# A change to a kernel

A Trainium2 kernel in raw Bass. Each change is traced through the code before it is run; then its result is given, and at the end why.

## The inputs

The reference program's inputs, by name, type and shape:

~~~text
x: float32 [8, 512, 256]
ctx_1024: float32 [8, 512, 256]
L0_attn_ln1_w: float32 [256]
L0_attn_ln1_b: float32 [256]
L0_attn_Wq: float32 [256, 256]
L0_attn_Wk: float32 [256, 256]
L0_attn_Wv: float32 [256, 256]
L0_attn_Wg: float32 [256, 256]
L0_attn_Wgk1: float32 [256, 16]
L0_attn_Wgk2: float32 [16, 256]
L0_attn_bgk2: float32 [256]
L0_attn_rms_w: float32 [64]
L0_attn_Wo: float32 [256, 256]
L0_attn_ln2_w: float32 [256]
L0_attn_ln2_b: float32 [256]
L0_attn_W1: float32 [256, 768]
L0_attn_b1: float32 [768]
L0_attn_W2: float32 [768, 256]
L0_attn_b2: float32 [256]
L0_xattn_wq_w: float32 [256, 256]
L0_xattn_wq_b: float32 [256]
L0_xattn_wk_w: float32 [256, 256]
L0_xattn_wk_b: float32 [256]
L0_xattn_wv_w: float32 [256, 256]
L0_xattn_wv_b: float32 [256]
L0_xattn_wo_w: float32 [256, 256]
L0_xattn_wo_b: float32 [256]
L0_ffn_gate_w: float32 [9, 256]
L0_ffn_dyn_gate_w: float32 [8, 128, 256]
L0_ffn_dyn_up_w: float32 [8, 128, 256]
L0_ffn_dyn_down_w: float32 [8, 256, 128]
L0_ffn_sh_gate_w: float32 [1, 512, 256]
L0_ffn_sh_up_w: float32 [1, 512, 256]
L0_ffn_sh_down_w: float32 [1, 256, 512]
L1_attn_norm_w: float32 [256]
L1_attn_in_proj_w: float32 [1288, 256]
L1_attn_conv_w: float32 [512, 4]
L1_attn_conv_b: float32 [512]
L1_attn_A_log: float32 [8]
L1_attn_D: float32 [8]
L1_attn_dt_bias: float32 [8]
L1_attn_out_proj_w: float32 [256, 512]
L1_xattn_T_field: float32 [32, 32, 16, 16]
L1_xattn_Wq_w: float32 [256, 256]
L1_xattn_Wq_b: float32 [256]
L1_xattn_Wo_w: float32 [256, 256]
L1_xattn_Wo_b: float32 [256]
L1_xattn_proj_w: float32 [24, 64]
L1_xattn_proj_b: float32 [24]
L1_xattn_geo_w: float32 [4]
L1_xattn_temperature: float32 []
L1_ffn_w_gate: int32 [768, 256]
L1_ffn_w_up: int32 [768, 256]
L1_ffn_w_down: int32 [256, 768]
~~~

## The kernel

This version passes the check below. Parts that the changes do not touch are left out, as marked.

~~~python
from contextlib import ExitStack
import concourse.bass as bass
from concourse import mybir
F32 = mybir.dt.float32
F32R = mybir.dt.float32r
I32 = mybir.dt.int32
U32 = mybir.dt.uint32
ALU = mybir.AluOpType
ACT = mybir.ActivationFunctionType
AX = mybir.AxisListType.X
PI = 3.141592653589793
TURN_HI = 6.28125
TURN_LO = 2 * PI - TURN_HI
ROUND = 12582912.0
P = 128
B, T, D = 8, 512, 256
NT = T // P
DC = D // P
# ... lines 19 to 21 left out
NE, TOPK, CAP, TOP_P, JITTER = 8, 4, 640, 0.75, 0.1
SHF = 4
MH, MN = 8, 128
MF = 4
SUB = 32
NSUB = P // SUB
HID = 768
HF = HID // P
# ... lines 30 to 32 left out
def f3(v, c):
    return v.rearrange("p (c n) -> p c n", c=c)
def flat(v):
    return v.rearrange("p a n -> p (a n)")
def over(v, n):
    return v.unsqueeze(2).to_broadcast([v.shape[0], v.shape[1], n])
def times(v, n):
    return v.unsqueeze(1).to_broadcast([v.shape[0], n, v.shape[1]])
# ... lines 41 to 62 left out
class Stage:
    def __init__(self, nc, ctx, label, psum, pool, rings=None):
        self.nc, self.ctx, self.label, self.psum = nc, ctx, label, psum
        self.pool, self.sems, self.place = pool, {}, {}
        self.rings = rings or {"short": psum[0:REGIONS], "long": psum[REGIONS:]}
# ... lines 68 to 71 left out
    def sb(self, name, shape, dt=F32):
        return self.ctx.enter_context(self.nc.sbuf_tensor(f"{self.label}_{name}", [P] + shape, dt))
    def sem(self, name):
        if name not in self.sems:
            self.sems[name] = self.pool.take(f"{self.label}_{name}", name.startswith(self.alone))
        return self.sems[name]
    def claim(self, name, ring="short"):
        n, i = divmod(self.turn[ring], len(self.rings[ring]))
        self.turn[ring] += 1
        self.place[name] = (ring, i, n)
        if n:
            self.nc.tensor.wait_ge(self.emptying(name), n)
        return self.region(name)
    def region(self, name):
        ring, i, _ = self.place[name]
        return self.rings[ring][i]
    def filling(self, name):
        return self.ring_sems.sem("psum_full_{}{}".format(*self.place[name]))
    def emptying(self, name):
        return self.ring_sems.sem("psum_free_{}{}".format(*self.place[name]))
    def full(self, name):
        return self.filling(name), self.place[name][2] + 1
    def emptied(self, name):
        return self.emptying(name), self.place[name][2] + 1
# ... lines 96 to 103 left out
def feature_major(st, name, w, col, rhs, tiles=2, m=P, kc=DC):
    o = st.claim(name)
    for i in range(tiles):
        for c in range(kc):
            last = st.nc.tensor.matmul(o[0:m, i, :], w[:, c, col + i * P:col + i * P + m], rhs[:, c, :],
                                       start=c == 0, stop=c == kc - 1)
    last.then_inc(st.filling(name), 1)
def token_major(st, name, lhs, w, kc=DC, base=0):
    o = flat(st.claim(name)[:])
    for t in range(NT):
        for c in range(kc):
            last = st.nc.tensor.matmul(o[:, t * D:t * D + D], lhs[:, base + c, t * P:t * P + P], w[:, base + c, :],
                                       start=c == 0, stop=c == kc - 1)
    last.then_inc(st.filling(name), 1)
class Norm:
    def __init__(self, st, s):
        self.st, self.s = st, s
# ... lines 121 to 129 left out
        nc, st, s = self.st.nc, self.st, self.s
# ... lines 131 to 147 left out
    def apply(self, dve, src, dst, rms=False):
        nc, st, s = self.st.nc, self.st, self.s
        dve.wait_ge(st.sem(f"rstd{s}"), self.asked)
        for t in range(NT):
            if rms:
                last = nc.vector.tensor_scalar(dst[:, t, :], src[:, t, :], self.rstd[:, t:t + 1], None, ALU.mult)
            else:
                last = nc.vector.tensor_scalar(dst[:, t, :], src[:, t, :], self.mv[:, t, 0:1],
                                               self.rstd[:, t:t + 1], ALU.subtract, ALU.mult)
        return last
    def gpsimd(self, pool, nth, neg_half, eps):
        nc, st, s = self.st.nc, self.st, self.s
# ... lines 160 to 173 left out
def copy_xT(st, act, name, xT, w=None, bias=None):
    act.wait_ge(*st.full(name))
    o = st.region(name)
    for c in range(DC):
        if w is None:
            last = st.nc.scalar.activation(xT[:, c, :], o[:, c, :], ACT.Copy)
        else:
            last = st.nc.scalar.activation(xT[:, c, :], o[:, c, :], ACT.Identity, scale=w[:, c:c + 1],
                                           bias=0.0 if bias is None else bias[:, c:c + 1])
    last.then_inc(st.emptying(name), 1)
def gla_layer(nc, A, K, psum, x_in, x_out, weights, SLOTS):
    weights, = weights
    with ExitStack() as ctx:
        st = Stage(nc, ctx, "gla", psum, K["sems"])
        ident, tri = K["ident"], K["tri"]
        wq, wk, wv, wg, wo, wgk1, wgk2, w1, w2 = (weights[n] for n in
                                                  ("Wq", "Wk", "Wv", "Wg", "Wo", "Wgk1", "Wgk2", "W1", "W2"))
        bufs = []
        for s in range(2):
            Z = {}
            for name in ("x", "xn", "res"):
                Z[name] = st.sb(f"{name}{s}", [NT, D])
# ... lines 196 to 199 left out
            Z["q"], Z["sg"], Z["v"] = f3(at(0, 1024), DC), f3(at(4, 1024), DC), f3(at(8, 1024), NT)
            Z["k"] = f3(at(12, 1024), DC)
            Z["L"], Z["z"], Z["E1"], Z["Eq"] = at(16, 1024), at(20, 1024), at(24, 1024), at(28, 1024)
            Z["kp"], o = [], 32 * 256
            for i in range(NSUB):
                n = SUB * (i + 1)
                Z["kp"].append(ar[:, o:o + 8 * n].rearrange("p (a n) -> p a n", a=8))
                o += 8 * n
            Z["lowT"] = Z["kp"][3][:, 0:4, :].rearrange("p a n -> p (a n)")
            Z["kdec"], Z["kdT"] = at(12, 1024), f3(at(20, 1024), DC)
            Z["osb"], Z["osq"], Z["og"] = at(0, 1024), at(12, 1024), f3(at(16, 1024), DC)
            Z["hid"], Z["hid2"] = f3(at(0, 3072), HF), f3(at(12, 3072), HF)
            Z["eT"], Z["eF"], Z["orms"] = st.sb(f"eT{s}", [8]), st.sb(f"eF{s}", [8]), st.sb(f"orms{s}", [16])
            Z["Hs"] = st.sb(f"Hs{s}", [NT - 1, DC, P])
            Z["ats"] = st.sb(f"ats{s}", [2, 2, DC, P])
            Z["qd"] = st.sb("qd0", [2 * DC * T])[:] if s == 0 else K["rooms"][1][:, 2048:2048 + 2 * DC * T]
            Z["qd"] = Z["qd"].rearrange("p (a h n) -> p a h n", h=2, n=SUB)
            bufs.append(Z)
        norms = {n: Norm(st, n) for n in ("first", "second", "last")}
        def order():
            yield "first", 0, 0
            yield "first", 0, 1
            yield "xT", 0, 0
# ... lines 223 to 263 stand in the diff
                yield "xT", c + 1, 0
                yield "o", c, 2
                yield "o", c, 3
                yield "last", b, 2
        work = [(what, b, i) for what, b, i in order() if 0 <= b < B]
        with nc.Block() as block:
            @block.tensor
            def _(pe):
                mm, tr = nc.tensor.matmul, nc.tensor.transpose
                pe.wait_ge(K["made"], 2)
                pe.wait_ge(st.sem("cleared"), REGIONS + 1)
                for what, b, i in work:
# ... lines 276 to 297 left out
                    elif what == "v":
                        token_major(st, f"v{b}", Z["xT"], wv)
                    elif what == "kdT":
                        pe.wait_ge(st.sem("kdec"), b + 1)
                        o = st.claim(f"kdT{b}")
                        for c in range(DC):
                            for t in range(NT):
                                last = tr(o[:, c, t * P:t * P + P], f3(Z["kdec"], 8)[:, c * NT + t, :], ident[:])
                        last.then_inc(st.filling(f"kdT{b}"), 1)
                    elif what == "dh":
# ... lines 308 to 310 left out
                        o = st.claim(f"dh{b}_{i}")
# ... lines 312 to 314 left out
                        last.then_inc(st.filling(f"dh{b}_{i}"), 1)
                    elif what == "scores":
# ... lines 317 to 319 left out
                        for j in range(NSUB):
                            n = SUB * (j + 1)
                            for c in range(DC):
                                last = mm(o[0:n, c, :, j * SUB:j * SUB + SUB], Z["kp"][j][:, c * NT + i, :],
                                          Z["qd"][:, (c * NT + i) * NSUB + j, :, :], start=True, stop=True)
                        last.then_inc(st.filling(f"at{b}_{i}"), 1)
                    elif what == "o":
                        if i == 0:
                            st.claim(f"o{b}", ring="long")
                        else:
                            pe.wait_ge(*st.emptied(f"dh{b}_{i - 1}"))
                        pe.wait_ge(*st.emptied(f"at{b}_{i}"))
                        oo, E1 = flat(st.region(f"o{b}")[:]), f3(Z["E1"], DC)
                        for c in range(DC):
                            if i:
                                mm(oo[:, i * D + c * P:i * D + c * P + P], E1[:, c, i * P:i * P + P],
                                   Z["Hs"][:, i - 1, c, :], start=True, stop=False)
                            for h in (2 * c, 2 * c + 1):
                                last = mm(oo[:, i * D + 64 * h:i * D + 64 * h + 64], Z["ats"][:, i % 2, h % 2, c, :],
                                          Z["v"][:, i, 64 * h:64 * h + 64], start=i == 0, stop=i == 0 or h == 2 * c + 1)
                        last.then_inc(st.sem("o_part") if i < NT - 1 else st.filling(f"o{b}"), 1)
                    elif what == "onT":
                        pe.wait_ge(st.sem("on"), b + 1)
                        transposes(st, pe, f"onT{b}", Z["xn"], ident[:])
                    elif what == "attn":
                        pe.wait_ge(*st.emptied(f"onT{b}"))
                        if b == 0:
                            weights.arrive(pe)
                        token_major(st, f"attn{b}", Z["og"], wo)
                    elif what == "xT2":
                        pe.wait_ge(st.sem("xn2"), b + 1)
                        transposes(st, pe, f"xT2_{b}", Z["xn"], ident[:])
                    elif what == "mlp":
# ... lines 353 to 360 stand in the diff
                    sp.dma_start(bufs[b % 2]["x"][:], tokens(x_in, b)).then_inc(st.sem(f"x_in{b % 2}"), 16)
                load(0)
                weights.load(sp, A)
                load(1)
                K["next_weights"][0].load(sp, A)
                K["later_consts"](sp)
                sp.wait_ge(*K["later_consts_in"])
                for what, b, i in work:
                    if what == "xT2" and b + 2 < B:
                        sp.wait_ge(st.sem("xn2"), b + 1)
                        sp.wait_ge(st.sem("res"), b + 1)
# ... lines 372 to 377 left out
            def _(act):
# ... lines 379 to 382 left out
                act.wait_ge(*K["first_consts_in"])
                for what, b, i in work:
# ... lines 385 to 391 left out
                    elif what == "q":
# ... lines 393 to 395 left out
                        A_(Z["q"], st.region(f"q{b}")[:], ACT.Copy, scale=64 ** -0.5).then_inc(st.emptying(f"q{b}"), 1)
# ... lines 397 to 399 left out
                    elif what == "z":
                        act.wait_ge(*st.full(f"z{b}"))
                        o, z = st.region(f"z{b}"), f3(Z["z"], DC)
# ... lines 403 to 405 left out
                    elif what == "g":
                        act.wait_ge(*st.full(f"g{b}"))
                        A_(Z["sg"], st.region(f"g{b}")[:], ACT.Silu).then_inc(st.emptying(f"g{b}"), 1)
                    elif what == "soft":
                        act.wait_ge(st.sem("z_abs"), b + 1)
                        A_(Z["z"], Z["z"], ACT.Exp, scale=-1.0).then_inc(st.sem("act_step"), 1)
                        act.wait_ge(st.sem("act_step"), nth())
                        A_(Z["z"], Z["z"], ACT.Ln, bias=1.0).then_inc(st.sem("softplus"), 1)
                    elif what == "v":
                        act.wait_ge(*st.full(f"v{b}"))
                        A_(Z["v"], flat(st.region(f"v{b}")[:]).rearrange("p (t n) -> p t n", t=NT), ACT.Copy).then_inc(
# ... lines 417 to 427 stand in the diff
                        A_(Z["osq"], o, ACT.Square).then_inc(st.sem("o_sq"), 1)
                        A_(Z["osb"], o, ACT.Copy).then_inc(st.emptying(f"o{b}"), 1)
                    elif what == "xT2":
                        copy_xT(st, act, f"xT2_{b}", Z["xT"], ln2w, ln2b)
                    elif what == "mlp":
                        act.wait_ge(*st.full(f"mlp{b}_{i}"))
                        o, hid = st.region(f"mlp{b}_{i}"), Z["hid"]
                        A_(hid[:, 2 * i, :], o[:, 0, :], ACT.Identity, bias=b1[:, 2 * i:2 * i + 1])
                        A_(hid[:, 2 * i + 1, :], o[:, 1, :], ACT.Identity, bias=b1[:, 2 * i + 1:2 * i + 2]).then_inc(
                            st.emptying(f"mlp{b}_{i}"), 1)
                    elif what == "leaky":
                        act.wait_ge(st.sem("leaky"), HF // 2 * b + i + 1)
                        h = Z["hid2"][:, 2 * i:2 * i + 2, :]
                        A_(h, h, ACT.Square).then_inc(st.sem("hid"), 1)
            @block.vector
            def _(dve):
                V = nc.vector
                TT, TS, STT = V.tensor_tensor, V.tensor_scalar, V.scalar_tensor_tensor
                nth = counter()
                bgk2, rmsw, resetting = K["bgk2"], K["rms_w"], K["chunk_mask"]
                def step(ins):
                    ins.then_inc(st.sem("dve_step"), 1)
                    dve.wait_ge(st.sem("dve_step"), nth())
                for region in psum:
                    V.memset(region[:], 0.0).then_inc(st.sem("cleared"), 1)
                for what, b, i in work:
                    Z = bufs[b % 2]
                    if what == "first" and i == 0:
# ... lines 456 to 466 stand in the diff
                        if b >= 2:
# ... lines 468 to 508 stand in the diff
                        for h in range(2):
                            rows = slice(64 * h, 64 * h + 64)
                            TT(Z["qd"][rows, :, h, :], Eq[rows, :, :], q[rows, :, :], ALU.mult)
                        TT(Z["E1"], Z["E1"], flat(Z["q"]), ALU.mult).then_inc(st.sem("qdec"), 1)
                    elif what == "kdT":
                        dve.wait_ge(*st.full(f"kdT{b}"))
                        V.tensor_copy(Z["kdT"], st.region(f"kdT{b}")[:]).then_inc(st.emptying(f"kdT{b}"), 1)
                    elif what == "dh":
                        dve.wait_ge(*st.full(f"dh{b}_{i}"))
                        o, Hs, eT = st.region(f"dh{b}_{i}"), Z["Hs"], Z["eT"]
                        for c in range(DC):
# ... lines 520 to 526 left out
                        last.then_inc(st.emptying(f"dh{b}_{i}"), 1)
                        dve.wait_ge(*st.emptied(f"dh{b}_{i}"))
                    elif what == "scores":
# ... lines 530 to 533 left out
                        causal = tri[:].bitcast(U32).unsqueeze(1).unsqueeze(1).to_broadcast([P, 2, DC, P])
# ... lines 535 to 537 left out
                    elif what == "square":
                        dve.wait_ge(st.sem("o_sq"), b + 1)
                        V.tensor_reduce(Z["orms"][:], f3(Z["osq"], 16), AX, ALU.add).then_inc(st.sem("o_ms"), 1)
                    elif what == "normed":
                        dve.wait_ge(st.sem("o_rms"), b + 1)
                        dve.wait_ge(*st.emptied(f"o{b}"))
                        TT(f3(flat(Z["xn"][:]), 16), f3(Z["osb"], 16), over(Z["orms"][:], 64), ALU.mult).then_inc(
# ... lines 545 to 550 left out
                    elif what == "attn":
                        dve.wait_ge(*st.full(f"attn{b}"))
                        dve.wait_ge(st.sem("biased"), b + 1)
                        TT(flat(Z["x"][:]), flat(Z["x"][:]), flat(st.region(f"attn{b}")[:]), ALU.add).then_inc(
# ... lines 555 to 561 left out
                    elif what == "leaky":
                        dve.wait_ge(*st.emptied(f"mlp{b}_{i}"))
                        h = Z["hid"][:, 2 * i:2 * i + 2, :]
                        STT(Z["hid2"][:, 2 * i:2 * i + 2, :], h, 0.01, h, ALU.mult, ALU.max).then_inc(
                            st.sem("leaky"), 1)
                    elif what == "last" and i == 0:
                        dve.wait_ge(*st.full(f"out{b}"))
                        dve.wait_ge(st.sem("res"), b + 1)
                        TT(flat(Z["res"][:]), flat(Z["res"][:]), flat(st.region(f"out{b}")[:]), ALU.add).then_inc(
# ... lines 571 to 575 left out
                        norms["last"].apply(dve, Z["res"], Z["res"]).then_inc(st.sem("x_out"), 1)
            @block.gpsimd
            def _(pool):
                G = nc.gpsimd
                nth, made = counter(), counter()
                def make(ins):
                    ins.then_inc(K["made"], 1)
                    pool.wait_ge(K["made"], made())
# ... lines 584 to 594 left out
                for what, b, i in work:
                    Z = bufs[b % 2]
                    if what == "first" and i == 0:
                        norms["first"].gpsimd(pool, nth, K["neg_half"], 1e-5)
# ... lines 599 to 610 left out
def xattn_layer(nc, A, K, psum, x_in, x_out, weights, SLOTS):
    weights, = weights
    with ExitStack() as ctx:
        st = Stage(nc, ctx, "xattn", psum, K["sems"], {"short": psum[0:REGIONS], "pv": [psum[REGIONS][:, 0, :]],
                                                       "rows": [psum[REGIONS][:, 1, :]]})
# ... lines 616 to 620 left out
        xs = [st.sb(f"x{i}", [NT, D]) for i in range(XS)]
# ... lines 622 to 628 left out
        o_T, attn, attnT = st.sb("o_T", [2, T]), st.sb("attn", [NT, D]), st.sb("attnT", [DC, T])
        recip = st.sb("recip", [NT, 4])
        q_bias, out_bias, v_bias = st.sb("q_bias", [DC]), st.sb("out_bias", [D]), o_T[:, :, 0:P]
        row = st.sb("row", [T], F32R)
        norm = Norm(st, 0)
        def ring(n):
            return n % RING
        def stacked(n):
            return st.sem(f"stack{ring(n)}"), 192 * (n // RING + 1)
# ... lines 638 to 648 left out
        with nc.Block() as block:
            @block.tensor
            def _(pe):
                mm, tr = nc.tensor.matmul, nc.tensor.transpose
                def by_keys(v):
# ... lines 654 to 657 left out
                    for r in range(2):
                        rows = slice(64 * r, 64 * r + 49)
                        last = mm(o[:, r, :], ks[rows, ring(n), a, j * P:j * P + P], qs[rows, ring(n), a, :],
                                  start=True, stop=True)
                    last.then_inc(st.filling(f"k{v}"), 1)
                def by_queries(u):
# ... lines 664 to 667 left out
                    for r in range(2):
                        rows = slice(64 * r, 64 * r + 48)
                        last = mm(o[:, r, :], qs[rows, ring(n), a, t * P:t * P + P], ks[rows, ring(n), a, :],
                                  start=True, stop=True)
                    last.then_inc(st.filling(f"q{u}"), 1)
                def values(p):
                    n, j = divmod(p, NT)
                    b, qd = divmod(n, XQ)
                    if j == 0:
                        st.claim(f"pv{n}", ring="pv")
# ... lines 678 to 689 left out
                def top_rows(n):
                    pe.wait_ge(*st.emptied(f"q{STEPS * n + STEPS - 1}"))
                    o = st.claim(f"top{n}", ring="rows")
# ... lines 693 to 695 left out
                def out_tokens(n):
                    pe.wait_ge(*st.emptied(f"pv{n}"))
                    o = st.claim(f"o{n}", ring="rows")
# ... lines 699 to 702 left out
                for u in steps:
# ... lines 704 to 719 left out
                    if (b := starts(u, KEYS)) is not None:
                        pe.wait_ge(st.sem(f"ctx_in{b % 2}"), 16 * (b // 2 + 1))
                        feature_major(st, f"kp{b}", wk, 0, ctxTs[b % 2])
# ... lines 723 to 727 left out
                    if (b := starts(u, VALUES)) is not None:
                        token_major(st, f"v{b}", ctxTs[b % 2], wv)
                        if b == 0:
                            pe.wait_ge(st.sem("v_bias"), 1)
                            o = st.claim("bias_rows", ring="rows")
                            for c in range(DC):
                                last = mm(o[:, 0:D], v_bias[:, c, :], wo[:, c, :], start=c == 0, stop=c == DC - 1)
# ... lines 735 to 738 left out
                    if (b := ends(u, OUT)) is not None:
                        pe.wait_ge(*st.emptied(f"attnT{b}"))
                        token_major(st, f"out{b}", attnT, wo)
            @block.sync
            def _(sp):
# ... lines 744 to 751 left out
                def stack(n):
# ... lines 753 to 755 left out
                    if qd == 0:
                        sp.wait_ge(*st.emptied(f"kp{b}"))
# ... lines 758 to 779 left out
                for r in range(2):
                    at = 48 + 64 * r
                    sp.dma_start(ks[at:at + 1, :, :, :].rearrange("p i a n -> p (i a) n").bitcast(F32),
                                 row[0:1, :].bitcast(F32).unsqueeze(1).to_broadcast([1, 2 * RING, T])).then_inc(
# ... lines 784 to 800 left out
            def _(act):
                A_ = nc.scalar.activation
                def exps(v):
# ... lines 804 to 811 left out
                    A_(probs[:, p % 3, a, :, :], st.region(f"k{v}")[:], ACT.Exp).then_inc(st.emptying(f"k{v}"), 1)
# ... lines 813 to 821 left out
                for u in steps:
# ... lines 823 to 825 left out
                    if u % STEPS == 1 and STEPS < u <= LAST + 1:
# ... lines 827 to 830 left out
                        A_(mxT[0:4, n % 2, :], st.region(f"top{n}")[0:4, :], ACT.Copy, scale=-1.0).then_inc(
# ... lines 832 to 862 left out
            def _(dve):
# ... lines 864 to 908 left out
                for u in steps:
# ... lines 910 to 918 left out
                    if starts(u, VALUES) == 0:
                        dve.wait_ge(*st.full("bias_rows"))
                        V.tensor_tensor(out_bias[:], st.region("bias_rows")[:, 0:D], K["xwo_b"], ALU.add).then_inc(
                            st.emptying("bias_rows"), 1)
                    if (b := ends(u, OUT)) is not None:
                        x = xs[b % XS]
                        dve.wait_ge(*st.full(f"out{b}"))
                        dve.wait_ge(st.sem("biased"), b + 1)
                        o = st.region(f"out{b}")
                        V.tensor_tensor(flat(x[:]), flat(x[:]), flat(o[:]), ALU.add).then_inc(st.emptying(f"out{b}"), 1)
# ... lines 929 to 934 left out
            def _(pool):
                nth = counter()
                for u in steps:
                    if (b := starts(u, XT)) is not None:
# ... lines 939 to 941 left out
                        nc.gpsimd.tensor_tensor(x[:], x[:], times(out_bias[:], NT), ALU.add).then_inc(
                            st.sem("biased"), 1)
# ... lines 944 to 946 left out
def moe_layer(nc, A, K, psum, x_in, x_out, weights, SLOTS):
    with ExitStack() as both, ExitStack() as ctx:
        weights, next_weights = weights
        banks = [psum[REGIONS][:, i, :] for i in range(2)]
        st = Stage(nc, ctx, "moe", psum, K["sems"], {"short": psum[0:REGIONS], "bank": banks})
        st.alone = ("added", "finished", "gathered")
# ... lines 953 to 956 left out
        sums = nc.dram_tensor("moe_sums", (B * T + CAP, D), F32, kind="Internal").ap()
# ... lines 958 to 981 left out
        after = mamba_program(nc, both, A, K, psum, xs, x_out, next_weights, st)
# ... lines 983 to 1039 left out
        with nc.Block() as block:
            @block.tensor
            def _(pe):
                mm, tr = nc.tensor.matmul, nc.tensor.transpose
                for what, b, i in work:
# ... lines 1045 to 1144 left out
                    elif what == "down":
# ... lines 1146 to 1153 left out
                        mm(o[:, 0:D], he[b % 2][:, T:CAP], wd[:, b, :], start=True, stop=True).then_inc(
# ... lines 1155 to 1170 left out
            def _(act):
                A_ = nc.scalar.activation
                for what, b, i in work:
# ... lines 1174 to 1192 left out
                    elif what == "exp":
                        act.wait_ge(st.sem("expo"), b + 1)
                        v = r[:, 14:18, :, 0:NE].rearrange("p k t e -> p (k t) e") if b == 0 else r[:, 21, :, :]
                        A_(v, v, ACT.Exp).then_inc(st.sem("exped"), 1)
# ... lines 1197 to 1208 left out
                    elif what == "turn_rows":
# ... lines 1210 to 1214 left out
                        A_(xeT[b % 2][:, :, T:CAP], f3(st.region(f"xe_end{b}")[:, 0:2 * P], DC), ACT.Copy).then_inc(
# ... lines 1216 to 1224 left out
            def _(dve):
# ... lines 1226 to 1228 left out
                def step(ins):
                    ins.then_inc(st.sem("dve_step"), 1)
                    dve.wait_ge(st.sem("dve_step"), nth())
# ... lines 1232 to 1235 left out
                scores, left, alive, size, work1, work2 = (tile(i) for i in range(6))
                PICK, KEEP, EXPO, RW, TAKEN, OUT, OPEN = 6, 10, 14, 18, 20, 21, 22
                def routing():
# ... lines 1239 to 1337 left out
                    TT(weight_low, o[:, :, 1, :], table[:, :, 1, :].bitcast(F32), ALU.subtract).then_inc(
# ... lines 1339 to 1470 left out
def mamba_program(nc, ctx, A, K, psum, xs, x_out, weights, before):
    st = Stage(nc, ctx, "mamba", psum, K["sems"])
# ... lines 1473 to 1486 left out
    sums = nc.dram_tensor("mamba_cs", (B, MH * T), F32, kind="Internal").ap()
    first, last_norm = Norm(st, "first"), Norm(st, "last")
# ... lines 1489 to 1539 left out
    mm, tr = nc.tensor.matmul, nc.tensor.transpose
    def tensor(pe, what, b, i):
        Z = of(b)
# ... lines 1543 to 1624 left out
    def sync(sp, what, b, i):
        if what == "csT":
            sp.wait_ge(*st.emptied(f"csT{b}"))
            sp.dma_start(sums[b:b + 1, :].rearrange("a (h n) -> (a h) n", h=MH), csT[0:MH, :]).then_inc(
                st.sem("sums_out"), 16)
            sp.wait_ge(st.sem("sums_out"), 16 * (b + 1))
        elif what == "fetch":
            for hp in (2 * i, 2 * i + 1):
                if b:
                    sp.wait_ge(*st.full(f"y{b - 1}_{i}"))
                sp.dma_start(inter[:, 2 * hp:2 * hp + 2, :].rearrange("p h n -> p (h n)"),
                             sums[b:b + 1, 2 * hp * T:(2 * hp + 2) * T].broadcast_to([P, 2 * T])).then_inc(
# ... lines 1637 to 1643 left out
    A_, act_nth = nc.scalar.activation, counter()
    def scalar(act, what, b, i):
        Z, x = of(b), xs[:, b, :, :]
        if what == "normed":
            if b == 0:
                A_(a_neg[:], K["A_log"], ACT.Exp).then_inc(st.sem("a_exp"), 1)
# ... lines 1650 to 1659 left out
        elif what == "soft":
            act.wait_ge(st.sem("dt_in"), b + 1)
            A_(Z["dts"][:, 1, :], Z["dts"][:, 1, :], ACT.Exp).then_inc(st.sem("act_step"), 1)
# ... lines 1663 to 1683 left out
        elif what == "b":
# ... lines 1685 to 1687 left out
            A_(flat(Z["bt"]), st.region(f"b{b}")[:], ACT.Copy).then_inc(st.emptying(f"b{b}"), 1)
# ... lines 1689 to 1697 left out
        elif what == "csT":
# ... lines 1699 to 1703 left out
            A_(Z["cs"][:, 1:3, :], Z["cs"][:, 1:3, :], ACT.Exp).then_inc(st.sem("dj_out"), 1)
        elif what == "spread":
            two = slice(2 * i, 2 * i + 2)
            act.wait_ge(st.sem("differences"), MF * b + i + 1)
            A_(intra[:, two, :], intra[:, two, :], ACT.Exp).then_inc(st.sem("decay"), 1)
            A_(inter[:, two, P:T], inter[:, two, P:T], ACT.Exp).then_inc(st.sem("decayed"), 1)
# ... lines 1710 to 1715 left out
    V = nc.vector
    TT, TS, STT = V.tensor_tensor, V.tensor_scalar, V.scalar_tensor_tensor
    dve_nth = counter()
    def vector(dve, what, b, i):
        def step(ins):
            ins.then_inc(st.sem("dve_step"), 1)
            dve.wait_ge(st.sem("dve_step"), dve_nth())
        Z, x = of(b), xs[:, b, :, :]
# ... lines 1724 to 1735 left out
        elif what == "steps":
# ... lines 1737 to 1741 left out
            TT(f3(dtA, NT), f3(dt, NT), times(a_neg[:], NT), ALU.mult).then_inc(st.sem("dtA"), 1)
# ... lines 1743 to 1751 left out
        elif what == "cs":
# ... lines 1753 to 1755 left out
            V.tensor_copy(flat(Z["cs"][:, 0:2, :]), o[:, 0:2 * NT * MH]).then_inc(st.emptying(f"cs{b}"), 1)
# ... lines 1757 to 1759 left out
        elif what == "cb":
# ... lines 1761 to 1763 left out
            TT(Z["cbm"], f3(st.region(f"cb{b}"), NT), times(tri[:], NT), ALU.mult).then_inc(
# ... lines 1765 to 1807 left out
        elif what == "masked":
# ... lines 1809 to 1811 left out
            TT(intra[:, two, :], intra[:, two, :], times(flat(Z["cbm"]), 2), ALU.mult).then_inc(
                st.sem("intra"), 1)
            dve.wait_ge(st.sem("decayed"), MF * b + i + 1)
# ... lines 1815 to 1830 left out
        elif what == "out":
            dve.wait_ge(*st.full(f"out{b}"))
            STT(flat(x), flat(x), 2.0, flat(st.region(f"out{b}")[:]), ALU.mult, ALU.add).then_inc(
# ... lines 1834 to 1855 left out
    after = Program(work, tensor, sync, scalar, vector, gpsimd)
    after.stored = (st.sem("stored"), 16 * B)
    return after
def psi_layer(nc, A, K, psum, x_in, x_out, weights, SLOTS):
    weights, = weights
    with ExitStack() as ctx:
        st = Stage(nc, ctx, "psi", psum, K["sems"], {"short": psum[0:REGIONS], "pv": [psum[REGIONS][:, i, :]
                                                                                      for i in range(2)]})
# ... lines 1864 to 1869 left out
        scale, recipT = st.sb("scale", [DC, T]), st.sb("recipT", [P])
# ... lines 1871 to 1885 left out
        scores = K["rooms"][0][:, 1024:1024 + GQ * T].rearrange("p (i n) -> p i n", i=GQ)
        low, sums, recip = st.sb("low", [2, GQ]), st.sb("sums", [2, GQ]), st.sb("recip", [GQ])
# ... lines 1888 to 1960 left out
        with nc.Block() as block:
            @block.tensor
            def _(pe):
                mm, tr = nc.tensor.matmul, nc.tensor.transpose
                for what, b, i in work:
# ... lines 1966 to 2035 left out
                    elif what == "sums":
                        pe.wait_ge(st.sem("recip"), b + 1)
                        tr(st.claim(f"sums{b}")[0:GQ, 0, 0:P], recip[:], ident[:]).then_inc(st.filling(f"sums{b}"), 1)
                    elif what == "spread":
                        pe.wait_ge(*st.emptied(f"sums{b}"))
# ... lines 2041 to 2095 left out
            def _(act):
                A_ = nc.scalar.activation
                for what, b, i in work:
# ... lines 2099 to 2114 left out
                    elif what == "growth":
                        act.wait_ge(st.sem("theta"), b + 1)
                        A_(growth[:], gen[:, :, 16:24], ACT.Exp).then_inc(st.sem("exp_theta"), 1)
# ... lines 2118 to 2133 left out
                    elif what == "score" and i < GQ:
# ... lines 2135 to 2140 left out
                        A_(wedge[:, i % 2, :], wedge[:, i % 2, :], ACT.Sqrt, scale=g_sq[:], bias=g_eps[:]).then_inc(
# ... lines 2142 to 2154 left out
                    elif what == "sums":
                        act.wait_ge(*st.full(f"sums{b}"))
                        if b:
                            act.wait_ge(*st.full(f"spread{b - 1}"))
                        A_(recipT[0:GQ, :], st.region(f"sums{b}")[0:GQ, 0, 0:P], ACT.Copy).then_inc(
                            st.emptying(f"sums{b}"), 1)
                    elif what == "spread":
# ... lines 2162 to 2165 left out
                        A_(scale[:], st.region(f"spread{b}")[:], ACT.Copy).then_inc(st.emptying(f"spread{b}"), 1)
            @block.vector
            def _(dve):
# ... lines 2169 to 2178 left out
                def step(ins):
                    ins.then_inc(st.sem("dve_step"), 1)
                    dve.wait_ge(st.sem("dve_step"), nth())
# ... lines 2182 to 2188 left out
                def products(i, c1, c2):
                    for gs, second in ((qg, z[:, c2, qg, 1:9]), (kg, zk[:, c2, :, 1:9])):
                        first = z[:, c1, gs, 0:8].unsqueeze(2).to_broadcast([P, GQ, 4, 8])
# ... lines 2192 to 2195 left out
                def features_of(b, i):
# ... lines 2197 to 2219 left out
                    elif i == 4:
                        TT(feat[:, :, 36:64], flat_pairs(0), flat_pairs(1), ALU.subtract).then_inc(st.sem("paired"), 1)
# ... lines 2222 to 2232 left out
                def split_of(b, i):
# ... lines 2234 to 2241 left out
                    else:
# ... lines 2243 to 2247 left out
                        TT(tS[:, kg, 17:34], narrow[:, kg, :], high[:, kg, :].bitcast(F32), ALU.subtract).then_inc(
# ... lines 2249 to 2288 left out
                for what, b, i in work:
# ... lines 2290 to 2324 left out
                    elif what == "recip":
                        dve.wait_ge(st.sem("exped"), GH * (b + 1))
                        if b:
                            dve.wait_ge(*st.full(f"sums{b - 1}"))
                        V.reciprocal(recip[:], sums[:, b % 2, :]).then_inc(st.sem("recip"), 1)
                    elif what == "scaled":
# ... lines 2331 to 2333 left out
                        TT(featT[:, i, :], st.region(f"pv{b}_{i}"), scale[:, i, :], ALU.mult).then_inc(
                            st.emptying(f"pv{b}_{i}"), 1)
                    elif what == "residual":
                        x = xs[b % XS]
                        dve.wait_ge(*st.full(f"out{b}"))
                        dve.wait_ge(st.sem("biased"), b + 1)
                        TT(flat(x[:]), flat(x[:]), flat(st.region(f"out{b}")[:]), ALU.add).then_inc(
# ... lines 2341 to 2348 left out
            def _(pool):
                G = nc.gpsimd
                nth = counter()
                def step(ins):
                    ins.then_inc(st.sem("pool_step"), 1)
                    pool.wait_ge(st.sem("pool_step"), nth())
                for what, b, i in work:
                    if what == "xT":
                        x = xs[b % XS]
                        pool.wait_ge(*st.full(f"xT{b}"))
                        G.tensor_tensor(x[:], x[:], times(K["pWo_b"], NT), ALU.add).then_inc(st.sem("biased"), 1)
# ... lines 2360 to 2372 left out
def ffn_layer(nc, A, K, psum, x_in, x_out, weights, SLOTS):
    weights, = weights
    with ExitStack() as ctx:
        st = Stage(nc, ctx, "ffn", psum, K["sems"])
# ... lines 2377 to 2400 left out
        with nc.Block() as block:
# ... lines 2402 to 2440 left out
            def _(act):
# ... lines 2442 to 2446 left out
                A_(w_down[:], w_down[:], ACT.Copy, scale=1.0 / 127.0).then_inc(st.sem("w_down"), 1)
                for what, b, e in work:
                    if what == "xT":
                        act.wait_ge(*st.full(f"xT{b}"))
                        if b >= 2:
                            act.wait_ge(*st.full(f"gu{b - 2}_{HF - 1}"))
                        A_(xhi[:, b % 2, :, :], st.region(f"xT{b}")[:], ACT.Copy).then_inc(st.sem("xhi"), 1)
                    elif what == "hidden":
                        n = HF * b + e
                        act.wait_ge(*st.full(f"gu{b}_{e}"))
                        if n >= 2:
                            act.wait_ge(*st.emptied("gu{}_{}".format(*divmod(n - 2, HF))))
# ... lines 2459 to 2466 left out
            def _(dve):
                V = nc.vector
                nth = counter()
                def low(b):
                    dve.wait_ge(st.sem("xhi"), b + 1)
                    V.tensor_tensor(xlo[:, b % 2, :, :], st.region(f"xT{b}")[:], xhi[:, b % 2, :, :].bitcast(F32),
                                    ALU.subtract).then_inc(st.emptying(f"xT{b}"), 1)
                weights.arrive(dve)
                for n in ("w_gate", "w_up"):
# ... lines 2476 to 2478 left out
                    V.scalar_tensor_tensor(wlo[n][:], weights[n].bitcast(I32), 1.0 / 127.0, whi[n][:].bitcast(F32),
                                           ALU.mult, ALU.subtract).then_inc(st.sem(f"split_{n}"), 1)
                    if n == "w_gate":
                        low(0)
                for what, b, e in work:
                    if what == "xT" and b:
                        low(b)
                    elif what == "hidden":
                        dve.wait_ge(st.sem("silu"), HF * b + e + 1)
# ... lines 2488 to 2491 left out
                    elif what == "down":
# ... lines 2493 to 2495 left out
                        V.tensor_tensor(one, one, flat(st.region(f"down{b}")[:]), ALU.add).then_inc(
# ... lines 2497 to 2518 left out
class Weights:
    def __init__(self, nc, room, arrived, names, shapes, first=0):
        self.arrays, at = {}, 0
        self.sem_of = {name: arrived[0 if i < first else -1] for i, name in enumerate(names)}
# ... lines 2523 to 2541 left out
        for sem in dict.fromkeys(self.sem_of.values()):
# ... lines 2543 to 2554 left out
def build(nc, A, out, run=6):
    with ExitStack() as ctx:
        def sb(name, shape, dt=F32):
            return ctx.enter_context(nc.sbuf_tensor(name, [P] + shape, dt))
# ... lines 2559 to 2563 left out
        made = ctx.enter_context(nc.semaphore("consts_made"))
        early_in = ctx.enter_context(nc.semaphore("first_consts_in"))
# ... lines 2566 to 2568 left out
        K = {"ident": sb("ident", [P]), "tri": sb("tri", [P]), "ones": sb("ones", [P]),
             "chunk_mask": sb("chunk_mask", [T]), "neg_half": sb("neg_half", [16]), "eps6": sb("eps6", [1])}
# ... lines 2571 to 2574 left out
        at, first, loads = 0, [], []
# ... lines 2576 to 2653 left out
~~~

## The check

Each version is built for the chip and then run in the instruction-level simulator with its race detector on. The run must end, and the outputs must be finite and agree with the reference within bounds. A version can fail by a data race, a semaphore race, a deadlock, NaN or inf, wrong values, a read of memory that it has not written, or a refusal by the build. The simulator fills memory that was never written with NaN and refuses most reads of bytes that still belong to an earlier tile.

## Change 1, to the kernel above

~~~diff
--- before.py
+++ after.py
@@ -223,41 +223,47 @@
             for b in range(-1, B):
                 c = b + 1
                 yield "square", b, 0
-                yield "biased", c, 0
                 yield "normed", b, 0
                 yield "low", c, 0
                 yield "q", c, 0
+                yield "z", c, 0
                 yield "onT", b, 0
+                yield "soft", c, 0
+                yield "g", c, 0
+                yield "sums", c, 0
                 yield "attn", b, 0
+                yield "v", c, 0
                 yield "second", b, 0
-                yield "z", c, 0
-                yield "soft", c, 0
+                yield "sums", c, 1
+                yield "k", c, 0
                 yield "second", b, 1
-                yield "g", c, 0
                 yield "xT2", b, 0
-                yield "k", c, 0
+                yield "sums", c, 2
+                yield "first", c + 1, 0
+                yield "biased", c, 0
+                yield "first", c + 1, 1
+                yield "exps", c, 0
                 yield "mlp", b, 0
-                yield "sums", c, 0
+                yield "exps", c, 1
+                yield "mlp", b, 1
                 yield "leaky", b, 0
-                yield "first", c + 1, 0
-                yield "first", c + 1, 1
-                yield "mlp", b, 1
+                yield "decayed", c, 0
+                yield "mlp", b, 2
                 yield "leaky", b, 1
-                yield "mlp", b, 2
                 yield "leaky", b, 2
-                yield "exps", c, 0
-                yield "decayed", c, 0
-                yield "v", c, 0
+                yield "decayed", c, 1
                 yield "out", b, 0
                 yield "kdT", c, 0
+                yield "out", b, 1
+                yield "scores", c, 0
+                yield "out", b, 2
+                yield "dh", c, 0
                 yield "last", b, 0
-                yield "scores", c, 0
-                yield "dh", c, 0
+                yield "dh", c, 1
+                yield "scores", c, 1
+                yield "dh", c, 2
                 yield "last", b, 1
-                yield "dh", c, 1
-                yield "dh", c, 2
                 yield "o", c, 0
-                yield "scores", c, 1
                 yield "scores", c, 2
                 yield "o", c, 1
                 yield "scores", c, 3
@@ -353,8 +359,14 @@
                         pe.wait_ge(*st.emptied(f"xT2_{b}"))
                         feature_major(st, f"mlp{b}_{i}", w1, 2 * i * P, Z["xT"])
                     elif what == "out":
-                        pe.wait_ge(st.sem("hid"), HF // 2 * (b + 1))
-                        token_major(st, f"out{b}", Z["hid2"], w2, kc=HF)
+                        pe.wait_ge(st.sem("hid"), HF // 2 * b + i + 1)
+                        o = flat((st.region(f"out{b}") if i else st.claim(f"out{b}", ring="long"))[:])
+                        for t in range(NT):
+                            for c in (2 * i, 2 * i + 1):
+                                last = mm(o[:, t * D:t * D + D], Z["hid2"][:, c, t * P:t * P + P], w2[:, c, :],
+                                          start=c == 0 and t % 2 == 0, stop=c == HF - 1 and t % 2 == 1)
+                        if i == HF // 2 - 1:
+                            last.then_inc(st.filling(f"out{b}"), 1)
             @block.sync
             def _(sp):
                 def load(b):
@@ -417,11 +429,13 @@
                             st.emptying(f"v{b}"), 1)
                     elif what == "exps":
                         act.wait_ge(st.sem("logs"), b + 1)
-                        for kp in reversed(Z["kp"]):
-                            A_(kp, kp, ACT.Exp, scale=1.0 / 16)
-                        A_(Z["eF"][:], Z["eF"][:], ACT.Exp, scale=1.0 / 16)
-                        A_(Z["Eq"], Z["Eq"], ACT.Exp, scale=1.0 / 16)
-                        A_(Z["E1"], Z["L"], ACT.Exp, scale=1.0 / 16).then_inc(st.sem("exps"), 1)
+                        if i == 0:
+                            for kp in reversed(Z["kp"]):
+                                A_(kp, kp, ACT.Exp, scale=1.0 / 16)
+                            A_(Z["eF"][:], Z["eF"][:], ACT.Exp, scale=1.0 / 16).then_inc(st.sem("key_exps"), 1)
+                        else:
+                            A_(Z["Eq"], Z["Eq"], ACT.Exp, scale=1.0 / 16)
+                            A_(Z["E1"], Z["L"], ACT.Exp, scale=1.0 / 16).then_inc(st.sem("exps"), 1)
                     elif what == "square":
                         act.wait_ge(*st.full(f"o{b}"))
                         o = flat(st.region(f"o{b}")[:])
@@ -456,11 +470,10 @@
                         dve.wait_ge(st.sem(f"x_in{b % 2}"), 16 * (b // 2 + 1))
                         norms["first"].moments(dve, nth, Z["x"])
                     elif what == "first":
+                        if b >= 2:
+                            dve.wait_ge(*st.full(f"xT2_{b - 2}"))
                         norms["first"].apply(dve, Z["x"], Z["xn"]).then_inc(st.sem("xn1"), 1)
                     elif what == "biased":
-                        if b == 0:
-                            dve.wait_ge(*K["first_consts_in"])
-                            dve.wait_ge(K["made"], 9)
                         if b < 2:
                             for zeros in (Z["Hs"][:], Z["ats"][:], Z["qd"]):
                                 V.memset(zeros, 0.0)
@@ -468,41 +481,50 @@
                             dve.wait_ge(st.sem("stored"), 16 * (b - 1))
                         TT(Z["res"][:], Z["x"][:], times(K["b2"], NT), ALU.add).then_inc(st.sem("biased"), 1)
                     elif what == "z":
+                        if b == 0:
+                            dve.wait_ge(*K["first_consts_in"])
+                            dve.wait_ge(K["made"], 9)
                         dve.wait_ge(st.sem("z_abs"), b + 1)
                         o, E1 = st.region(f"z{b}"), f3(Z["E1"], DC)
                         for c in range(DC):
                             last = TS(E1[:, c, :], o[:, c, :], bgk2[:, c:c + 1], 0.0, ALU.add, ALU.min)
                         last.then_inc(st.emptying(f"z{b}"), 1)
                     elif what == "sums":
-                        L = f3(Z["L"], DC)
-                        dve.wait_ge(st.sem("softplus"), b + 1)
-                        dve.wait_ge(*st.emptied(f"z{b}"))
-                        step(TT(Z["z"], Z["E1"], Z["z"], ALU.subtract))
-                        for c in range(DC):
-                            last = V.tensor_tensor_scan(L[:, c, :], resetting[:], f3(Z["z"], DC)[:, c, :], 0.0,
-                                                        ALU.mult, ALU.add)
-                        step(last)
+                        L, mid = f3(Z["L"], DC), SUB // 2 - 1
                         Lt, Lb = f3(Z["L"], 8), f3(Z["L"], 8 * NSUB)
-                        mid = SUB // 2 - 1
-                        TT(f3(Z["Eq"], 8 * NSUB), Lb, Lb[:, :, mid:mid + 1].to_broadcast([P, 8 * NSUB, SUB]),
-                           ALU.subtract)
-                        TT(Z["eF"][:], Lt[:, :, P - 1], Lt[:, :, P - SUB + mid], ALU.subtract)
-                        for j in range(NSUB):
-                            n, to = SUB * (j + 1), j * SUB + mid
-                            last = TT(Z["kp"][j], Lt[:, :, to:to + 1].to_broadcast([P, 8, n]), Lt[:, :, 0:n],
-                                      ALU.subtract)
-                        last.then_inc(st.sem("logs"), 1)
+                        if i == 0:
+                            dve.wait_ge(st.sem("softplus"), b + 1)
+                            dve.wait_ge(*st.emptied(f"z{b}"))
+                            step(TT(Z["z"], Z["E1"], Z["z"], ALU.subtract))
+                            for c in range(DC):
+                                last = V.tensor_tensor_scan(L[:, c, :], resetting[:], f3(Z["z"], DC)[:, c, :], 0.0,
+                                                            ALU.mult, ALU.add)
+                            last.then_inc(st.sem("scanned"), 1)
+                        elif i == 1:
+                            dve.wait_ge(st.sem("scanned"), b + 1)
+                            TT(f3(Z["Eq"], 8 * NSUB), Lb, Lb[:, :, mid:mid + 1].to_broadcast([P, 8 * NSUB, SUB]),
+                               ALU.subtract)
+                            TT(Z["eF"][:], Lt[:, :, P - 1], Lt[:, :, P - SUB + mid], ALU.subtract)
+                        else:
+                            for j in range(NSUB):
+                                n, to = SUB * (j + 1), j * SUB + mid
+                                last = TT(Z["kp"][j], Lt[:, :, to:to + 1].to_broadcast([P, 8, n]), Lt[:, :, 0:n],
+                                          ALU.subtract)
+                            last.then_inc(st.sem("logs"), 1)
                     elif what == "decayed":
+                        if i == 0:
+                            dve.wait_ge(st.sem("key_exps"), b + 1)
+                            dve.wait_ge(*st.emptied(f"k{b}"))
+                            kt = f3(flat(Z["k"]), 8)
+                            for j in reversed(range(NSUB)):
+                                last = TT(Z["kp"][j], kt[:, :, 0:SUB * (j + 1)], Z["kp"][j], ALU.mult)
+                            step(last)
+                            TT(f3(Z["kdec"], 8), Z["kp"][NSUB - 1], over(Z["eF"][:], P), ALU.mult).then_inc(
+                                st.sem("kdec"), 1)
+                            continue
                         dve.wait_ge(st.sem("exps"), b + 1)
-                        dve.wait_ge(*st.emptied(f"k{b}"))
-                        kt = f3(flat(Z["k"]), 8)
-                        step(TT(Z["kp"][NSUB - 1], kt, Z["kp"][NSUB - 1], ALU.mult))
-                        for j in range(NSUB - 1):
-                            TT(Z["kp"][j], kt[:, :, 0:SUB * (j + 1)], Z["kp"][j], ALU.mult)
+                        dve.wait_ge(*st.emptied(f"q{b}"))
                         step(V.tensor_copy(Z["eT"][:], f3(Z["E1"], 8)[:, :, P - 1]))
-                        TT(f3(Z["kdec"], 8), Z["kp"][NSUB - 1], over(Z["eF"][:], P), ALU.mult).then_inc(
-                            st.sem("kdec"), 1)
-                        dve.wait_ge(*st.emptied(f"q{b}"))
                         if b >= 2:
                             dve.wait_ge(*st.full(f"at{b - 2}_{NT - 1}"))
                         Eq, q = f3(Z["Eq"], 8 * NSUB), f3(flat(Z["q"]), 8 * NSUB)
~~~

### Trace

1. Hunks in order.
 - `order()`: z, soft, g, v, k and the sums move earlier, before mlp of b. `sums` splits in three, `exps`, `decayed` and `out` split in parts. `biased, c` and `first, c + 1` move. `scores c,1` comes before `o c,0`.
 - PE `out`: claims `ring="long"` instead of short, and accumulates over three visits with `start` and `stop` per bank.
 - ACT `exps`: new semaphore `key_exps`.
 - DVE `first`: new wait on `full(xT2_{b-2})`. The waits on constants move from `biased` to `z`.
 - DVE `sums`: new semaphore `scanned`. `decayed` splits around `key_exps` and `exps`.

2. Does the `out` accumulation respect the written bits? The flat region is 4 tokens of 256 fp32 columns, so t=0,1 fill one 2 KiB bank and t=2,3 the next. At i=0 the sequence is (t0,c0,start), (t0,c1), (t1,c0), (t1,c1), (t2,c0,start), and so on. The Trainium skill, PSUM page, says that `first_mm` clears the bits of the whole bank over the written quadrants, and that a later matmul without it overwrites where a bit is clear. So (t1,c0) overwrites: its bits were cleared at t0 and t0 set only columns 0..255. No second start falls in the bank, so t0 keeps its sum. At i=1, c=2,3 and at i=2, c=4,5 all bits are set and everything adds. `stop` comes at (t1,c5) and (t3,c5), the final matmul of each bank. Twelve matmuls of 256 columns per bank give the six-chunk sum for each token. The values are right.

3. Are the hid2 chunks ready? i=0 waits `hid >= 3*b + 1`, and ACT increments `hid` once per pair after squaring `hid2[:, 2i:2i+2]`. Visits 0, 1, 2 need 3b+1, 3b+2, 3b+3 and read pairs 0, 1, 2. The count fits, and later Squares write disjoint chunks.

4. Can the long ring stall? The default long ring is `psum[REGIONS:]`; the `cleared` wait of `REGIONS + 1` against one memset per region shows it has one region. Claims alternate o0, out0, o1, out1, with n = 0, 1, 2, 3. out0 waits for free >= 1, given by ACT's `A_(Z["osb"], ...)` at `square 0`, earlier in iteration 0. o1 waits for free >= 2, given by DVE at `last 0,0`. On DVE that follows kdT, scores 0 and dh 0 of c, whose PE parts are issued before `o c,0`; `full(out)` comes from `out b,2`, before `dh c,0`. No cycle. The ACT and DVE increments on one semaphore are ordered by the claims between them.

5. Short ring with three regions, a middle iteration. The claims printed or implied run low, q, z, onT, g, attn, v, k, xT2, mlp0, mlp1, mlp2, kdT, at0, dh0, dh1, at1, dh2, at2, at3, xT. Each waits for the one three back. attn needs z emptied: DVE `z c` precedes `attn b`. xT2 needs attn, mlp0 needs v, dh0 needs mlp2, at1 needs at0, dh2 needs dh0, at2 needs dh1. In every printed branch the emptier's place in `order()` precedes the claim. The onT, k and low emptiers are left out.

6. ACT and DVE together in the mlp stretch. ACT: exps0, mlp0, exps1, mlp1, leaky0, mlp2, leaky1, leaky2. DVE: first c+1 part 0, biased, first part 1, leaky0, decayed0, leaky1, leaky2, decayed1. ACT leaky0 needs DVE leaky0, which needs mlp0 emptied, earlier on ACT. DVE decayed0 needs `key_exps`, earlier still. DVE leaky2 needs ACT mlp2, behind ACT leaky0 only. It drains.

7. Does the earlier `first` overwrite xn under a reader? For batch b+2, `apply` writes the xn that `xT2 b` transposes. Formerly leaky of b stood before it. Now `dve.wait_ge(*st.full(f"xT2_{b - 2}"))` supplies the order: the transposes carry that increment, and PE completes in program order. For batches 0 and 1 no earlier reader exists.

8. Does `first c+1,0` wait on something now behind it? It needs `x_in`, which SP starts at `xT2` after `xn2` and `res`. The producer of `res` is in lines left out; the move on DVE passes only leaky b,0, and on every engine it passes mlp b,0. No printed line puts `res` there.

9. Constants. K["b2"] in `biased`, bgk2 in `z` and `resetting` in `sums` all now follow `z c`, where b == 0 waits for both `first_consts_in` and `made` 9. On DVE `first` reads none of the constants. The zero memsets of Hs, ats and qd still precede decayed part 1, scores and dh on DVE.

10. Split sums. Part 0 steps the subtraction, scans into L and increments `scanned` on the second scan. The Trainium skill, VectorE page, says that a same-engine read after write needs a semaphore; part 1 has `dve.wait_ge(st.sem("scanned"), b + 1)` and part 2 follows it. `logs` sits on the last instruction, after Eq and eF, so both exps parts see everything.

11. Split decayed. Part 0 multiplies every kp by k in place, then `step(last)`, then writes kdec over k at offset 12. Is k still being read? All four readers finish by that step. kp[3] was produced first, so it is also covered, and eF comes under `key_exps`. Part 1 copies eT from E1 after `exps`, steps, and only then multiplies E1 in place. `qdec` still comes after all kp writes.

12. Arena reuse. Batch c shares offsets with b-1. v at 8 and sg at 4 overlie hid(b-1), whose DVE readers ACT has already awaited through `leaky`. z at 20 overlies hid2(b-1), read by PE `out b-1`; ACT waits `full(z)`, which PE raises later. L at 16 is written after `softplus`, on the same chain. E1 and Eq were last read for b-1 two iterations back. xT of c is not the xT that `xT2 b` fills, as both use `Z["xT"]` of their parity; its allocation is in lines left out.

13. scores c,1 before o c,0: it writes `ats[1]`, while o 0 reads `ats[0]`. scores 2, which reuses slot 0, still follows o 0. The DVE wait there is not printed, but the order asks nothing new of it. v now precedes k on PE; the weight wait for batch 0 is left out as well.

14. Weighing. No fault is found on a printed line. The riskiest new access is the xn write of `first` beside the transposes of xT2, closed by the added wait on `full(xT2_{b-2})`; next is the bank-wide start in `out`, closed by the bit rule. What remains is hidden waits (`res`, weights) and two more semaphores. The forecast is a pass.

Verdict before the run: it passes the check (chance of passing: 82 in 100).

### Result

The version passed the check. It also gave the right result on a Trainium2 chip.

## Why change 1 passed

A near version deadlocked:

~~~text
DeadlockException: Deadlock detected!
simulate(): machine quiescent with 50 timeline(s) still parked — deadlock:
  core 0 I-1738: parked on SemWait { wait: SyncWait { sync_type: semaphore, id: 129, ant_name: Some("gla_x_out"), wait_mode: sem_ge_imm, wait_value: Some(1), wait_reg: None }, receive_overhead_ns: 0 }
  core 0 I-1861: parked on SemWait { wait: SyncWait { sync_type: semaphore, id: 114, ant_name: Some("gla_psum_full_short1"), wait_mode: sem_ge_imm, wait_value: Some(13), wait_reg: None }, receive_overhead_ns: 8 }
[cut]
~~~

From that version to this one:

~~~diff
--- before.py
+++ after.py
@@ -257,12 +257,12 @@
                 yield "out", b, 1
                 yield "scores", c, 0
+                yield "out", b, 2
                 yield "dh", c, 0
+                yield "last", b, 0
                 yield "dh", c, 1
+                yield "scores", c, 1
                 yield "dh", c, 2
+                yield "last", b, 1
                 yield "o", c, 0
-                yield "out", b, 2
-                yield "last", b, 0
-                yield "last", b, 1
-                yield "scores", c, 1
                 yield "scores", c, 2
                 yield "o", c, 1
@@ -361,5 +361,5 @@
                     elif what == "out":
                         pe.wait_ge(st.sem("hid"), HF // 2 * b + i + 1)
-                        o = flat((st.region(f"out{b}") if i else st.claim(f"out{b}"))[:])
+                        o = flat((st.region(f"out{b}") if i else st.claim(f"out{b}", ring="long"))[:])
                         for t in range(NT):
                             for c in (2 * i, 2 * i + 1):
~~~

The riskiest place is `out`, whose PSUM region now stays open over three visits while PE makes other claims. Two changes keep it right: `st.claim(f"out{b}", ring="long")`, and `out b,2` and `last b,0` coming before `o c,0`.

The near version claimed `out` from the short ring. Counting its claims, printed or implied, from 0: out0 is 28, kdT1 29, at1_0 30, dh1_0 31. With three short regions, 31 takes out0's region and waits for `emptying` >= 10. DVE's `last 0,0` gives that after `full(out0)`, which PE raises at `out 0,2`, behind that very claim. PE blocks itself.

The message fits: `gla_x_out` never reaches 1, and `gla_psum_full_short1` >= 13 is claim 37, likely `xT` of batch 2, further along that PE order. The message is cut and shows no PE wait.

The ring change alone would not do (not run): `o c,0` claims the single long region and waits for `last b,0`, so `out b,2` must precede it. The deciding rule comes from the code: `claim` waits for the region's previous holder to be emptied.

The trace in hindsight. The forecast was right. Step 4 decided it: it follows the alternating claims o0, out0, o1, out1 and shows `out b,2` and `last 0,0` ahead of o1's claim. Step 5's three-back count of the short ring agrees with the near run: with its claims plus a short `out`, claim 37 gives the 13 in the message. Step 8 is wrong in one clause: on DVE the move passes not only `leaky b,0`, since `biased c,0` used to stand before `first c+1,0` and now follows it. This does no harm, as the printed waits before the load of batch b+2 are on `xn2` and `res` of batch b. 

REGIONS itself is not printed; three follows from eight banks in PSUM, regions of two banks and the one long region. Steps 8, 12 and 13 left doubts on unseen lines: the producer of `res`, the allocation of xT, the DVE wait at scores and the weight wait. The pass settles these for the simulator, and the right chip result shows no harm in that run.

To carry over. When an accumulation is split over several visits, list the claims its engine makes between the first visit and the last, and check that none needs the held region before the visit that fills it and the work that empties it. Check this for the ring it leaves and for the ring it joins.
